# A change to a kernel

A Trainium2 kernel in Tile for eight cores. Each change is traced through the code before it is run; then its result is given, and at the end why.

## The inputs

From the reference program:

~~~python
kernel_name = 'mk_xattn_ffn_d1_seqx_r4_fa5268'
~~~

The reference program's inputs, by name, type and shape, before any split over the cores:

~~~text
x: bfloat16 [16, 512, 256]
ctx_768: bfloat16 [16, 1601, 192]
L0_xattn_Wq: bfloat16 [256, 256]
L0_xattn_Wk: bfloat16 [192, 256]
L0_xattn_Wv: bfloat16 [192, 256]
L0_xattn_Wo: bfloat16 [256, 256]
L0_xattn_bo: bfloat16 [256]
L0_ffn_w_gate: bfloat16 [704, 256]
L0_ffn_w_up: bfloat16 [704, 256]
L0_ffn_w_down: bfloat16 [256, 704]
~~~

## The kernel

This version passes the check below.

~~~python
from concourse import mybir
import concourse.bass as bass
from concourse.masks import make_identity
A = mybir.AluOpType
AF = mybir.ActivationFunctionType
AX = mybir.AxisListType
F32 = mybir.dt.float32
BF = mybir.dt.bfloat16
I32 = mybir.dt.int32
PSUM = bass.MemoryType.PSUM
B = 2
N = 512
M = 1601
NCH = 13
MT = 65
D = 256
C = 192
FF = 704
def input_shard_spec():
    core = ("core_a", "core_b", "hbm")
    return {"x": (core, None, None), "ctx_768": (core, None, None)}
class Kern:
    def __init__(self, tc, ins, outs):
        self.tc, self.nc, self.ins, self.out = tc, tc.nc, ins, outs[0]
    def quant(self, src, P, F, dst, pre, pool_tt):
        nc, w = self.nc, self.work
        nb = F // 16
        blk = lambda ap: ap.rearrange("p (b k) -> p b k", k=16)
        bc = lambda ap: ap.unsqueeze(2).to_broadcast([P, nb, 16])
        tt = nc.gpsimd.tensor_tensor if pool_tt else nc.vector.tensor_tensor
        am = w.tile([P, nb], F32, name="q_am", tag="q_am")
        sc = w.tile([P, nb], F32, name="q_sc", tag="q_sc")
        r = w.tile([P, nb], F32, name="q_r", tag="q_r")
        v = w.tile([P, F], F32, name="q_v", tag="q_v")
        e = w.tile([P, F], I32, name="q_e", tag="q_e", bufs=1)
        m = w.tile([P, F], BF, name="q_m", tag="q_m")
        t = w.tile([P, F], BF, name="q_t", tag="q_t")
        q = w.tile([P, F], BF, name="q_q", tag="q_q")
        nc.vector.tensor_reduce(out=am[:], in_=blk(src), axis=AX.X, op=A.max, apply_absolute_value=True)
        nc.vector.tensor_scalar(out=sc[:], in0=am[:], scalar1=pre / 6.0, scalar2=1e-12, op0=A.mult, op1=A.max)
        nc.vector.reciprocal(out=r[:], in_=sc[:])
        nc.vector.tensor_scalar(out=r[:], in0=r[:], scalar1=pre * (1.0 - 2.0 ** -20), scalar2=None, op0=A.mult)
        tt(out=blk(v[:]), in0=blk(src), in1=bc(r[:]), op=A.mult)
        nc.vector.tensor_scalar(out=e[:], in0=v[:].bitcast(I32), scalar1=0x7F800000, scalar2=None, op0=A.bitwise_and)
        nc.vector.tensor_scalar(out=m[:], in0=e[:].bitcast(F32), scalar1=1.0, scalar2=96.0, op0=A.max, op1=A.mult)
        tt(out=t[:], in0=v[:], in1=m[:], op=A.add)
        tt(out=q[:], in0=t[:], in1=m[:], op=A.subtract)
        tt(out=blk(dst), in0=blk(q[:]), in1=bc(sc[:]), op=A.mult)
    def consts(self):
        nc, k = self.nc, self.keep
        self.ident_b = k.tile([128, 128], BF, name="ident_b")
        self.ident_f = k.tile([128, 128], F32, name="ident_f")
        make_identity(nc, self.ident_b[:])
        make_identity(nc, self.ident_f[:])
        self.mhalf = k.tile([128, 4], F32, name="mhalf")
        nc.gpsimd.memset(self.mhalf[:], -0.5)
    def load(self):
        nc, k, ins = self.nc, self.keep, self.ins
        self.xs, self.cs = [], []
        for b in range(B):
            self.xs.append(k.tile([128, 4, D], BF, name=f"xs{b}"))
            self.cs.append(k.tile([128, NCH, C], BF, name=f"cs{b}"))
        self.wq_r = k.tile([128, 2, D], BF, name="wq_r")
        self.wk_r = k.tile([128, 2, D], BF, name="wk_r")
        self.wv = k.tile([128, 2, D], BF, name="wv")
        self.wo = k.tile([128, 2, D], BF, name="wo")
        self.bo = k.tile([128, D], BF, name="bo")
        def ld_x(b, eng):
            eng.dma_start(out=self.xs[b][:], in_=ins["x"][b].rearrange("(t p) d -> p t d", p=128))
        def ld_c(b, eng, eng2):
            src = ins["ctx_768"][b][0:1536].rearrange("(p c) k -> p c k", c=12)
            for i, e in ((0, eng), (1, eng2)):
                e.dma_start(out=self.cs[b][:, 6 * i:6 * i + 6, :], in_=src[:, 6 * i:6 * i + 6, :])
            eng2.dma_start(out=self.cs[b][0:MT, 12, :], in_=ins["ctx_768"][b][1536:M])
        ld_x(0, nc.sync)
        ld_c(0, nc.scalar, nc.sync)
        nc.scalar.dma_start(out=self.wk_r[:, 0, :], in_=ins["L0_xattn_Wk"][0:128])
        nc.scalar.dma_start(out=self.wk_r[0:64, 1, :], in_=ins["L0_xattn_Wk"][128:C])
        nc.sync.dma_start(out=self.wq_r[:], in_=ins["L0_xattn_Wq"][:, :].rearrange("(k p) e -> p k e", p=128))
        nc.scalar.dma_start(out=self.wv[:, 0, :], in_=ins["L0_xattn_Wv"][0:128])
        nc.scalar.dma_start(out=self.wv[0:64, 1, :], in_=ins["L0_xattn_Wv"][128:C])
        ld_x(1, nc.sync)
        ld_c(1, nc.sync, nc.sync)
        nc.sync.dma_start(out=self.wo[:], in_=ins["L0_xattn_Wo"][:, :].rearrange("(k p) e -> p k e", p=128))
        nc.sync.dma_start(out=self.bo[:], in_=ins["L0_xattn_bo"][:].unsqueeze(0).to_broadcast([128, D]))
        self.wg_r = k.tile([128, 6, D], BF, name="wg_r")
        self.wu_r = k.tile([128, 6, D], BF, name="wu_r")
        self.wd_r = k.tile([128, 2, FF], BF, name="wd_r")
        for t, nm in ((self.wg_r, "L0_ffn_w_gate"), (self.wu_r, "L0_ffn_w_up")):
            nc.sync.dma_start(out=t[:, 0:5, :], in_=ins[nm][0:640].rearrange("(i p) k -> p i k", p=128))
            nc.sync.dma_start(out=t[0:64, 5, :], in_=ins[nm][640:FF])
        nc.sync.dma_start(out=self.wd_r[:], in_=ins["L0_ffn_w_down"][:, :].rearrange("(i p) k -> p i k", p=128))
    def pads(self):
        nc, k = self.nc, self.keep
        self.wq = k.tile([128, 2, 16, 32], BF, name="wq")
        self.wk = k.tile([128, 2, 16, 32], BF, name="wk")
        nc.vector.memset(self.wk[:], 0.0)
        nc.vector.memset(self.wq[:], 0.0)
        nc.vector.tensor_copy(out=self.wk[:, 0, :, 0:16], in_=self.wk_r[:, 0, :].rearrange("p (h d) -> p h d", d=16))
        nc.vector.tensor_copy(out=self.wk[0:64, 1, :, 0:16], in_=self.wk_r[0:64, 1, :].rearrange("p (h d) -> p h d", d=16))
        for i in range(2):
            nc.vector.tensor_scalar(out=self.wq[:, i, :, 0:16], in0=self.wq_r[:, i, :].rearrange("p (h d) -> p h d", d=16),
                                    scalar1=0.25, scalar2=None, op0=A.mult)
        self.va = [k.tile([128, NCH, 16, 32], BF, name=f"va{b}") for b in range(B)]
        for b in range(B):
            nc.gpsimd.memset(self.va[b][:], 0.0)
            nc.gpsimd.memset(self.va[b][:, :, :, 16:17], 1.0)
    def ln(self, src, P, T, dst, tag):
        nc, w = self.nc, self.work
        st = w.tile([128, T, 6], F32, name="ln_st" + tag, tag="ln_st" + tag)
        mv = w.tile([128, T, 2], F32, name="ln_mv" + tag, tag="ln_mv" + tag)
        rs = w.tile([128, T], F32, name="ln_rs" + tag, tag="ln_rs" + tag)
        for t in range(T):
            nc.vector.bn_stats(out=st[:, t, :], in_=src(t))
        for t in range(T):
            nc.vector.bn_aggr(out=mv[:, t, :], in_=st[:, t, :])
        nc.vector.tensor_scalar(out=rs[:], in0=mv[:, :, 1], scalar1=1e-5, scalar2=None, op0=A.add)
        nc.gpsimd.tensor_tensor(out=rs[:], in0=rs[:], in1=self.mhalf[:, 0:T], op=A.pow)
        for t in range(T):
            nc.vector.tensor_scalar(out=dst(t), in0=src(t), scalar1=mv[:, t, 0:1], scalar2=rs[:, t:t + 1],
                                    op0=A.subtract, op1=A.mult)
    def evict(self, out, in_, i):
        if i % 2 and self.startup:
            self.nc.scalar.copy(out=out, in_=in_)
        else:
            self.nc.vector.tensor_copy(out=out, in_=in_)
    def ps_m(self, shape, dt):
        return self.psm.tile(shape, dt, name="pm", tag="m")
    def ps_big(self, shape, dt):
        return self.pss.tile(shape, dt, name="psb", tag="s")
    def prep(self, b):
        nc, k, w = self.nc, self.keep, self.work
        self.startup = b == 0
        xn = w.tile([128, 4, D], BF, name="xn", tag="xn", bufs=1)
        xT = w.tile([128, 2, N], BF, name="xT", tag="xT", bufs=1)
        self.ln(lambda t: self.xs[b][:, t, :], 128, 4, lambda t: xn[:, t, :], "1")
        cT0 = w.tile([128, M], BF, name="cT0", tag="cT0", bufs=1)
        cT1 = w.tile([64, M], BF, name="cT1", tag="cT1", bufs=1)
        n = 0
        for part, (dst, w0, pw) in enumerate(((cT0, 0, 128), (cT1, 128, 64))):
            for c0 in range(0, NCH, 8):
                cc = list(range(c0, min(NCH, c0 + 8)))
                ps = self.ps_m([128, 1024], BF)
                tot = 0
                for c in cc:
                    mm = 128 if c < 12 else MT
                    nc.tensor.transpose(ps[0:pw, (c - c0) * 128:(c - c0) * 128 + mm], self.cs[b][0:mm, c, w0:w0 + pw],
                                        self.ident_b[0:mm, 0:mm])
                    tot += mm
                self.evict(dst[0:pw, c0 * 128:c0 * 128 + tot], ps[0:pw, 0:tot], n)
                n += 1
        for kk in range(2):
            ps = self.ps_m([128, 1024], BF)
            for t in range(4):
                nc.tensor.transpose(ps[:, t * 128:(t + 1) * 128], xn[:, t, kk * 128:(kk + 1) * 128], self.ident_b[:])
            self.evict(xT[:, kk, :], ps[:, 0:N], n)
            n += 1
        self.kT[b], self.qT[b] = [], []
        for g in range(4):
            kt = k.tile([128, NCH * 128], BF, name=f"kT{b}{g}")
            nc.gpsimd.memset(kt[:, M:NCH * 128], 0.0)
            qt = k.tile([128, N], BF, name=f"qT{b}{g}")
            self.kT[b].append(kt)
            self.qT[b].append(qt)
            ps = self.ps_m([128, N], F32)
            for kk in range(2):
                nc.tensor.matmul(ps[:], lhsT=self.wq[:, kk, 4 * g:4 * g + 4, :], rhs=xT[:, kk, :], start=kk == 0, stop=kk == 1)
            self.evict(qt[:], ps[:], n)
            n += 1
            for m0 in range(0, M, 512):
                mm = min(512, M - m0)
                ps = self.ps_m([128, 512], F32)
                nc.tensor.matmul(ps[:, 0:mm], lhsT=self.wk[:, 0, 4 * g:4 * g + 4, :], rhs=cT0[:, m0:m0 + mm], start=True, stop=False)
                nc.tensor.matmul(ps[:, 0:mm], lhsT=self.wk[0:64, 1, 4 * g:4 * g + 4, :], rhs=cT1[:, m0:m0 + mm], start=False, stop=True)
                self.evict(kt[:, m0:m0 + mm], ps[:, 0:mm], n)
                n += 1
            if g == 0:
                for c in range(NCH):
                    mm = 128 if c < 12 else MT
                    ps = self.ps_m([128, 512], F32)
                    nc.tensor.matmul(ps[0:mm, 0:D], lhsT=cT0[:, c * 128:c * 128 + mm], rhs=self.wv[:, 0, :], start=True, stop=False)
                    nc.tensor.matmul(ps[0:mm, 0:D], lhsT=cT1[:, c * 128:c * 128 + mm], rhs=self.wv[0:64, 1, :], start=False, stop=True)
                    self.evict(self.va[b][0:mm, c, :, 0:16], ps[0:mm, 0:D].rearrange("p (h d) -> p h d", d=16), n)
                    n += 1
    def attn(self, b, after_group):
        nc, w = self.nc, self.work
        blocks = [(g, c, j) for g in range(4) for c in range(NCH) for j in range(4)]
        o = {}
        for u0 in range(0, len(blocks), 3):
            bl = blocks[u0:u0 + 3]
            s = self.pss.tile([128, 1536], F32, name="s", tag="s")
            p = self.pp.tile([128, 1536], BF, name="p", tag="p")
            for i, (g, c, j) in enumerate(bl):
                r = slice(32 * j, 32 * j + 32)
                nc.tensor.matmul(s[:, i * 512:(i + 1) * 512], lhsT=self.kT[b][g][r, c * 128:c * 128 + 128],
                                 rhs=self.qT[b][g][r, :], start=True, stop=True)
            pr = 128 if any(c < 12 for _, c, _ in bl) else MT
            nc.scalar.activation(out=p[0:pr, 0:512 * len(bl)], in_=s[0:pr, 0:512 * len(bl)], func=AF.Exp)
            done = []
            for i, (g, c, j) in enumerate(bl):
                mm = 128 if c < 12 else MT
                if g not in o:
                    o[g] = self.pso.tile([128, 512], F32, name="o", tag="o")
                nc.tensor.matmul(o[g][32 * j:32 * j + 32, :], lhsT=self.va[b][0:mm, c, 4 * g + j, :],
                                 rhs=p[0:mm, i * 512:(i + 1) * 512], start=c == 0, stop=c == NCH - 1)
                if c == NCH - 1 and j == 3:
                    done.append(g)
            for g in done:
                self.norm(b, g, o[g])
                after_group(g)
    def norm(self, b, g, o):
        nc, w = self.nc, self.work
        os = w.tile([128, 512], F32, name="os", tag="os", bufs=1)
        nc.vector.tensor_copy(out=os[:], in_=o[:])
        ps = self.ps_m([128, 512], F32)
        for t in range(4):
            nc.tensor.transpose(ps[:, t * 128:(t + 1) * 128], os[:, t * 128:(t + 1) * 128], self.ident_f[:])
        v = ps[:].rearrange("p (t h e) -> p t h e", t=4, h=4)
        rc = w.tile([128, 4, 4], F32, name="rc", tag="rc")
        nc.vector.reciprocal(out=rc[:], in_=v[:, :, :, 16])
        for t in range(4):
            nc.vector.tensor_tensor(out=self.on[b][:, t, 64 * g:64 * g + 64].rearrange("p (h d) -> p h d", d=16), in0=v[:, t, :, 0:16],
                                    in1=rc[:, t, :].unsqueeze(2).to_broadcast([128, 4, 16]), op=A.mult)
    def weights(self):
        nc, k, w = self.nc, self.keep, self.work
        self.wgT = k.tile([128, 2, FF], BF, name="wgT")
        self.wuT = k.tile([128, 2, FF], BF, name="wuT")
        self.wdT = k.tile([128, 6, D], BF, name="wdT")
        for src, dst in ((self.wg_r, self.wgT), (self.wu_r, self.wuT)):
            wq = src
            for i0, ni, P in ((0, 2, 128), (2, 2, 128), (4, 1, 128), (5, 1, 64)):
                self.quant(src[0:P, i0:i0 + ni, :].rearrange("p i k -> p (i k)"), P, ni * D,
                           wq[0:P, i0:i0 + ni, :].rearrange("p i k -> p (i k)"), 1.0, True)
            for kk in range(2):
                ps = self.ps_m([128, 1024], BF)
                for i in range(6):
                    P = 128 if i < 5 else 64
                    nc.tensor.transpose(ps[:, i * 128:i * 128 + P], wq[0:P, i, kk * 128:(kk + 1) * 128], self.ident_b[0:P, 0:P])
                nc.vector.tensor_copy(out=dst[:, kk, :], in_=ps[:, 0:FF])
        wq = self.wd_r
        for i in range(2):
            self.quant(self.wd_r[:, i, :], 128, FF, wq[:, i, :], 1.0, True)
        for c0, nch in ((0, 4), (4, 2)):
            ps = self.ps_m([128, 1024], BF)
            for c in range(c0, c0 + nch):
                P = 128 if c < 5 else 64
                for i in range(2):
                    nc.tensor.transpose(ps[0:P, (c - c0) * 256 + i * 128:(c - c0) * 256 + i * 128 + 128], wq[:, i, c * 128:c * 128 + P],
                                        self.ident_b[:])
            for c in range(c0, c0 + nch):
                P = 128 if c < 5 else 64
                nc.vector.tensor_copy(out=self.wdT[0:P, c, :], in_=ps[0:P, (c - c0) * 256:(c - c0) * 256 + 256])
    def ffn(self, b, t):
        nc, w = self.nc, self.work
        psb = self.ps_m([128, 1024], BF)
        for kk in range(2):
            nc.tensor.transpose(psb[:, kk * 128:(kk + 1) * 128], self.on[b][:, t, kk * 128:(kk + 1) * 128], self.ident_b[:])
        oT = w.tile([128, 2, 128], BF, name="oT", tag="oT")
        nc.vector.tensor_copy(out=oT[:].rearrange("p k n -> p (k n)"), in_=psb[:, 0:256])
        xb = w.tile([128, D], F32, name="xb", tag="xb")
        nc.gpsimd.tensor_tensor(out=xb[:], in0=self.xs[b][:, t, :], in1=self.bo[:], op=A.add)
        ps = self.ps_m([128, 512], F32)
        for kk in range(2):
            nc.tensor.matmul(ps[:, 0:D], lhsT=oT[:, kk, :], rhs=self.wo[:, kk, :], start=kk == 0, stop=kk == 1)
        x1 = w.tile([128, D], F32, name="x1", tag="x1")
        nc.vector.tensor_tensor(out=x1[:], in0=ps[:, 0:D], in1=xb[:], op=A.add)
        h0 = w.tile([128, D], F32, name="h0", tag="h0")
        self.ln(lambda _: x1[:], 128, 1, lambda _: h0[:], "2")
        hq = w.tile([128, D], BF, name="hq", tag="hq")
        self.quant(h0[:], 128, D, hq[:], 1.0, False)
        psb = self.ps_m([128, 1024], BF)
        for kk in range(2):
            nc.tensor.transpose(psb[:, kk * 128:(kk + 1) * 128], hq[:, kk * 128:(kk + 1) * 128], self.ident_b[:])
        hT = w.tile([128, 2, 128], BF, name="hT", tag="hT")
        nc.vector.tensor_copy(out=hT[:].rearrange("p k n -> p (k n)"), in_=psb[:, 0:256])
        h2 = w.tile([128, FF], F32, name="h2", tag="h2")
        for f0 in range(0, FF, 256):
            fw = min(256, FF - f0)
            ps = self.ps_m([128, 512], F32)
            for o0, wT in ((0, self.wgT), (256, self.wuT)):
                for kk in range(2):
                    nc.tensor.matmul(ps[:, o0:o0 + fw], lhsT=hT[:, kk, :], rhs=wT[:, kk, f0:f0 + fw], start=kk == 0, stop=kk == 1)
            th = w.tile([128, 256], F32, name="th", tag="th")
            nc.scalar.activation(out=th[:, 0:fw], in_=ps[:, 0:fw], func=AF.Tanh, scale=0.5)
            w1 = w.tile([128, 256], F32, name="w1", tag="w1")
            nc.vector.scalar_tensor_tensor(out=w1[:, 0:fw], in0=th[:, 0:fw], scalar=1.0, in1=ps[:, 0:fw], op0=A.add, op1=A.mult)
            nc.vector.tensor_tensor(out=h2[:, f0:f0 + fw], in0=w1[:, 0:fw], in1=ps[:, 256:256 + fw], op=A.mult)
        gq = w.tile([128, FF], BF, name="gq", tag="gq")
        self.quant(h2[:], 128, FF, gq[:], 0.5, False)
        psb = self.ps_m([128, 1024], BF)
        gT = w.tile([128, 6, 128], BF, name="gT", tag="gT", bufs=1)
        for i in range(6):
            P = 128 if i < 5 else 64
            nc.tensor.transpose(psb[0:P, i * 128:(i + 1) * 128], gq[:, i * 128:i * 128 + P], self.ident_b[:])
        nc.vector.tensor_copy(out=gT[:, 0:5, :].rearrange("p i n -> p (i n)"), in_=psb[:, 0:640])
        nc.vector.tensor_copy(out=gT[0:64, 5, :], in_=psb[0:64, 640:768])
        ps = self.ps_m([128, 512], F32)
        for i in range(6):
            P = 128 if i < 5 else 64
            nc.tensor.matmul(ps[:, 0:D], lhsT=gT[0:P, i, :], rhs=self.wdT[0:P, i, :], start=i == 0, stop=i == 5)
        nc.vector.tensor_tensor(out=self.mine[b][:, t, :], in0=ps[:, 0:D], in1=x1[:], op=A.add)
    def gather(self, b):
        nc, tc = self.nc, self.tc
        mine, every = self.mine[b], self.every[b]
        with tc.collective(replica_groups=[list(range(8))], shared_outs=[every[:]], sems=1) as cc:
            (recv,) = cc.sems
            cc.remote_dma_broadcast_einops(every[:], mine[:].rearrange("p t d -> p (t d)"), remote_sem=recv, repeat="R p f -> S p R f")
            cc.wait_inc(recv, 16, acquire=[every[:]])
        ov = self.out[:, :, :].rearrange("(r b) (t p) d -> b p r t d", b=B, p=128)[b]
        ev = every[:].rearrange("p r (t d) -> p r t d", t=4)
        for r in range(8):
            (nc.sync if r % 2 else nc.scalar).dma_start(out=ov[:, r], in_=ev[:, r])
    def run(self):
        tc = self.tc
        with (
            tc.tile_pool(name="keep", bufs=1) as self.keep,
            tc.tile_pool(name="work", bufs=2) as self.work,
            tc.tile_pool(name="pp", bufs=3) as self.pp,
            tc.tile_pool(name="pss", bufs=2, space=PSUM) as self.pss,
            tc.tile_pool(name="pso", bufs=1, space=PSUM) as self.pso,
            tc.tile_pool(name="psm", bufs=1, space=PSUM) as self.psm,
        ):
            k = self.keep
            self.kT, self.qT = {}, {}
            self.mine = [k.tile([128, 4, D], BF, name=f"mine{b}") for b in range(B)]
            self.on = [k.tile([128, 4, D], BF, name=f"on{b}") for b in range(B)]
            self.every = [k.tile([128, 8, 4 * D], BF, name=f"every{b}") for b in range(B)]
            self.load()
            self.consts()
            self.pads()
            self.prep(0)
            self.startup = False
            def ag0(g):
                if g == 0:
                    self.prep(1)
                if g == 1:
                    self.weights()
            def ag1(g):
                self.ffn(0, g)
            self.attn(0, ag0)
            self.attn(1, ag1)
            self.gather(0)
            for t in range(4):
                self.ffn(1, t)
            self.gather(1)
def kernel(tc, ins, outs):
    Kern(tc, ins, outs).run()
~~~

## The check

Each version is built for the chip and then run in the instruction-level simulator with its race detector on. The run must end, and the outputs must be finite and agree with the reference within bounds. A version can fail by a data race, a semaphore race, a deadlock, NaN or inf, wrong values, a read of memory that it has not written, or a refusal by the build. The simulator fills memory that was never written with NaN and refuses most reads of bytes that still belong to an earlier tile. Tile gives a tile its slot at its first write; tiles of one tag take their slots in the order in which the code first writes them, while other ready work may be reordered; a deadlock over slots is found when the kernel is built.

## Change 1, to the kernel above

~~~diff
--- before.py
+++ after.py
@@ -101,9 +101,8 @@
         for i in range(2):
             nc.vector.tensor_scalar(out=self.wq[:, i, :, 0:16], in0=self.wq_r[:, i, :].rearrange("p (h d) -> p h d", d=16),
                                     scalar1=0.25, scalar2=None, op0=A.mult)
-        self.va = [k.tile([128, NCH, 16, 32], BF, name=f"va{b}") for b in range(B)]
+        self.va = [k.tile([128, NCH, 16, 17], BF, name=f"va{b}") for b in range(B)]
         for b in range(B):
-            nc.gpsimd.memset(self.va[b][:], 0.0)
             nc.gpsimd.memset(self.va[b][:, :, :, 16:17], 1.0)
     def ln(self, src, P, T, dst, tag):
         nc, w = self.nc, self.work
@@ -119,137 +118,168 @@
         for t in range(T):
             nc.vector.tensor_scalar(out=dst(t), in0=src(t), scalar1=mv[:, t, 0:1], scalar2=rs[:, t:t + 1],
                                     op0=A.subtract, op1=A.mult)
-    def evict(self, out, in_, i):
-        if i % 2 and self.startup:
+    def evict(self, out, in_):
+        self.ev += 1
+        if self.ev % 2 and self.startup:
             self.nc.scalar.copy(out=out, in_=in_)
         else:
             self.nc.vector.tensor_copy(out=out, in_=in_)
     def ps_m(self, shape, dt):
-        return self.psm.tile(shape, dt, name="pm", tag="m")
-    def ps_big(self, shape, dt):
-        return self.pss.tile(shape, dt, name="psb", tag="s")
-    def prep(self, b):
-        nc, k, w = self.nc, self.keep, self.work
-        self.startup = b == 0
-        xn = w.tile([128, 4, D], BF, name="xn", tag="xn", bufs=1)
-        xT = w.tile([128, 2, N], BF, name="xT", tag="xT", bufs=1)
-        self.ln(lambda t: self.xs[b][:, t, :], 128, 4, lambda t: xn[:, t, :], "1")
-        cT0 = w.tile([128, M], BF, name="cT0", tag="cT0", bufs=1)
-        cT1 = w.tile([64, M], BF, name="cT1", tag="cT1", bufs=1)
-        n = 0
+        return self.psm_cur.tile(shape, dt, name="pm", tag="m")
+    def ctx_T(self, b):
+        nc, k = self.nc, self.keep
+        cT0, cT1 = self.cT[b] = (self.work.tile([128, M], BF, name="cT0", tag="cT0", bufs=1),
+                                 self.work.tile([64, M], BF, name="cT1", tag="cT1", bufs=1))
         for part, (dst, w0, pw) in enumerate(((cT0, 0, 128), (cT1, 128, 64))):
             for c0 in range(0, NCH, 8):
-                cc = list(range(c0, min(NCH, c0 + 8)))
                 ps = self.ps_m([128, 1024], BF)
                 tot = 0
-                for c in cc:
+                for c in range(c0, min(NCH, c0 + 8)):
                     mm = 128 if c < 12 else MT
                     nc.tensor.transpose(ps[0:pw, (c - c0) * 128:(c - c0) * 128 + mm], self.cs[b][0:mm, c, w0:w0 + pw],
                                         self.ident_b[0:mm, 0:mm])
                     tot += mm
-                self.evict(dst[0:pw, c0 * 128:c0 * 128 + tot], ps[0:pw, 0:tot], n)
-                n += 1
+                self.evict(dst[0:pw, c0 * 128:c0 * 128 + tot], ps[0:pw, 0:tot])
+                yield
+    def x_T(self, b):
+        nc, w = self.nc, self.work
+        xn = w.tile([128, 4, D], BF, name="xn", tag="xn", bufs=1)
+        self.xT[b] = w.tile([128, 2, N], BF, name="xT", tag="xT", bufs=1)
+        self.ln(lambda t: self.xs[b][:, t, :], 128, 4, lambda t: xn[:, t, :], "1")
+        yield
+        ps = self.ps_m([128, 1024], BF)
         for kk in range(2):
-            ps = self.ps_m([128, 1024], BF)
             for t in range(4):
-                nc.tensor.transpose(ps[:, t * 128:(t + 1) * 128], xn[:, t, kk * 128:(kk + 1) * 128], self.ident_b[:])
-            self.evict(xT[:, kk, :], ps[:, 0:N], n)
-            n += 1
-        self.kT[b], self.qT[b] = [], []
-        for g in range(4):
-            kt = k.tile([128, NCH * 128], BF, name=f"kT{b}{g}")
-            nc.gpsimd.memset(kt[:, M:NCH * 128], 0.0)
-            qt = k.tile([128, N], BF, name=f"qT{b}{g}")
-            self.kT[b].append(kt)
-            self.qT[b].append(qt)
-            ps = self.ps_m([128, N], F32)
-            for kk in range(2):
-                nc.tensor.matmul(ps[:], lhsT=self.wq[:, kk, 4 * g:4 * g + 4, :], rhs=xT[:, kk, :], start=kk == 0, stop=kk == 1)
-            self.evict(qt[:], ps[:], n)
-            n += 1
-            for m0 in range(0, M, 512):
-                mm = min(512, M - m0)
-                ps = self.ps_m([128, 512], F32)
-                nc.tensor.matmul(ps[:, 0:mm], lhsT=self.wk[:, 0, 4 * g:4 * g + 4, :], rhs=cT0[:, m0:m0 + mm], start=True, stop=False)
-                nc.tensor.matmul(ps[:, 0:mm], lhsT=self.wk[0:64, 1, 4 * g:4 * g + 4, :], rhs=cT1[:, m0:m0 + mm], start=False, stop=True)
-                self.evict(kt[:, m0:m0 + mm], ps[:, 0:mm], n)
-                n += 1
-            if g == 0:
-                for c in range(NCH):
-                    mm = 128 if c < 12 else MT
-                    ps = self.ps_m([128, 512], F32)
-                    nc.tensor.matmul(ps[0:mm, 0:D], lhsT=cT0[:, c * 128:c * 128 + mm], rhs=self.wv[:, 0, :], start=True, stop=False)
-                    nc.tensor.matmul(ps[0:mm, 0:D], lhsT=cT1[:, c * 128:c * 128 + mm], rhs=self.wv[0:64, 1, :], start=False, stop=True)
-                    self.evict(self.va[b][0:mm, c, :, 0:16], ps[0:mm, 0:D].rearrange("p (h d) -> p h d", d=16), n)
-                    n += 1
-    def attn(self, b, after_group):
-        nc, w = self.nc, self.work
-        blocks = [(g, c, j) for g in range(4) for c in range(NCH) for j in range(4)]
-        o = {}
-        for u0 in range(0, len(blocks), 3):
-            bl = blocks[u0:u0 + 3]
-            s = self.pss.tile([128, 1536], F32, name="s", tag="s")
-            p = self.pp.tile([128, 1536], BF, name="p", tag="p")
-            for i, (g, c, j) in enumerate(bl):
-                r = slice(32 * j, 32 * j + 32)
-                nc.tensor.matmul(s[:, i * 512:(i + 1) * 512], lhsT=self.kT[b][g][r, c * 128:c * 128 + 128],
-                                 rhs=self.qT[b][g][r, :], start=True, stop=True)
-            pr = 128 if any(c < 12 for _, c, _ in bl) else MT
-            nc.scalar.activation(out=p[0:pr, 0:512 * len(bl)], in_=s[0:pr, 0:512 * len(bl)], func=AF.Exp)
-            done = []
-            for i, (g, c, j) in enumerate(bl):
+                nc.tensor.transpose(ps[:, kk * 512 + t * 128:kk * 512 + (t + 1) * 128], xn[:, t, kk * 128:(kk + 1) * 128], self.ident_b[:])
+        self.evict(self.xT[b][:].rearrange("p k n -> p (k n)"), ps[:])
+        yield
+    def qk(self, b, g):
+        nc, k = self.nc, self.keep
+        cT0, cT1 = self.cT[b]
+        xT = self.xT[b]
+        kt = self.kT[b][g] = k.tile([128, NCH * 128], BF, name=f"kT{b}{g}")
+        qt = self.qT[b][g] = k.tile([128, N], BF, name=f"qT{b}{g}")
+        nc.gpsimd.memset(kt[:, M:NCH * 128], 0.0)
+        for m0 in range(0, M, 512):
+            mm = min(512, M - m0)
+            ps = self.ps_m([128, 512], F32)
+            nc.tensor.matmul(ps[:, 0:mm], lhsT=self.wk[:, 0, 4 * g:4 * g + 4, :], rhs=cT0[:, m0:m0 + mm], start=True, stop=False)
+            nc.tensor.matmul(ps[:, 0:mm], lhsT=self.wk[0:64, 1, 4 * g:4 * g + 4, :], rhs=cT1[:, m0:m0 + mm], start=False, stop=True)
+            self.evict(kt[:, m0:m0 + mm], ps[:, 0:mm])
+            yield
+        ps = self.ps_m([128, N], F32)
+        for kk in range(2):
+            nc.tensor.matmul(ps[:], lhsT=self.wq[:, kk, 4 * g:4 * g + 4, :], rhs=xT[:, kk, :], start=kk == 0, stop=kk == 1)
+        self.evict(qt[:], ps[:])
+        yield
+    def vproj(self, b):
+        nc = self.nc
+        cT0, cT1 = self.cT[b]
+        for c0 in range(0, NCH, 2):
+            nc2 = min(2, NCH - c0)
+            ps = self.ps_m([128, 512], F32)
+            for c in range(c0, c0 + nc2):
                 mm = 128 if c < 12 else MT
-                if g not in o:
-                    o[g] = self.pso.tile([128, 512], F32, name="o", tag="o")
-                nc.tensor.matmul(o[g][32 * j:32 * j + 32, :], lhsT=self.va[b][0:mm, c, 4 * g + j, :],
-                                 rhs=p[0:mm, i * 512:(i + 1) * 512], start=c == 0, stop=c == NCH - 1)
-                if c == NCH - 1 and j == 3:
-                    done.append(g)
-            for g in done:
-                self.norm(b, g, o[g])
-                after_group(g)
-    def norm(self, b, g, o):
-        nc, w = self.nc, self.work
-        os = w.tile([128, 512], F32, name="os", tag="os", bufs=1)
-        nc.vector.tensor_copy(out=os[:], in_=o[:])
+                o = (c - c0) * D
+                nc.tensor.matmul(ps[0:mm, o:o + D], lhsT=cT0[:, c * 128:c * 128 + mm], rhs=self.wv[:, 0, :], start=True, stop=False)
+                nc.tensor.matmul(ps[0:mm, o:o + D], lhsT=cT1[:, c * 128:c * 128 + mm], rhs=self.wv[0:64, 1, :], start=False, stop=True)
+            mm = 128 if c0 < 12 else MT
+            self.evict(self.va[b][0:mm, c0:c0 + nc2, :, 0:16].rearrange("p c h d -> p (c h) d"),
+                       ps[0:mm, 0:D * nc2].rearrange("p (h d) -> p h d", d=16))
+            yield
+    def phase(self, b, n0, W):
+        per = 512 // W
+        for sg in range(4 // per):
+            pairs = [(sg * per + gl, c) for c in range(NCH) for gl in range(per)]
+            for i in range(NCH):
+                for j in range(4):
+                    yield dict(b=b, n0=n0, W=W, j=j, pairs=pairs[i * per:(i + 1) * per], first=i == 0, last=i == NCH - 1, sg=sg)
+    def scores(self, un):
+        nc = self.nc
+        s = self.pss.tile([128, 1536], F32, name="s", tag="s")
+        for i, bk in enumerate(un):
+            r = slice(32 * bk["j"], 32 * bk["j"] + 32)
+            W = bk["W"]
+            for q, (g, c) in enumerate(bk["pairs"]):
+                nc.tensor.matmul(s[:, i * 512 + q * W:i * 512 + (q + 1) * W], lhsT=self.kT[bk["b"]][g][r, c * 128:c * 128 + 128],
+                                 rhs=self.qT[bk["b"]][g][r, bk["n0"]:bk["n0"] + W], start=True, stop=True)
+        return s
+    def exp(self, un, s):
+        p = self.pp.tile([128, 1536], BF, name="p", tag="p")
+        self.nc.scalar.activation(out=p[:, 0:512 * len(un)], in_=s[:, 0:512 * len(un)], func=AF.Exp)
+        return p
+    def av(self, un, p):
+        nc = self.nc
+        done = None
+        for i, bk in enumerate(un):
+            W, j, b = bk["W"], bk["j"], bk["b"]
+            per = 512 // W
+            for q, (g, c) in enumerate(bk["pairs"]):
+                mm = 128 if c < 12 else MT
+                gl = g % per
+                nc.tensor.matmul(self.o[32 * j:32 * j + 17, gl * W:(gl + 1) * W], lhsT=self.va[b][0:mm, c, 4 * g + j, :],
+                                 rhs=p[0:mm, i * 512 + q * W:i * 512 + (q + 1) * W], start=bk["first"] and q == 0, stop=c == NCH - 1,
+                                 skip_group_check=True)
+            if bk["last"] and j == 3:
+                done = bk
+                self.norm_a(bk)
+        return done
+    def norm_a(self, bk):
+        bk["os"] = os = self.work.tile([128, 512], F32, name="os", tag="os")
+        self.nc.vector.tensor_copy(out=os[:], in_=self.o[:])
+    def norm_b(self, bk):
+        nc, w, os = self.nc, self.work, bk["os"]
+        b, W, sg = bk["b"], bk["W"], bk["sg"]
         ps = self.ps_m([128, 512], F32)
         for t in range(4):
             nc.tensor.transpose(ps[:, t * 128:(t + 1) * 128], os[:, t * 128:(t + 1) * 128], self.ident_f[:])
         v = ps[:].rearrange("p (t h e) -> p t h e", t=4, h=4)
         rc = w.tile([128, 4, 4], F32, name="rc", tag="rc")
         nc.vector.reciprocal(out=rc[:], in_=v[:, :, :, 16])
-        for t in range(4):
-            nc.vector.tensor_tensor(out=self.on[b][:, t, 64 * g:64 * g + 64].rearrange("p (h d) -> p h d", d=16), in0=v[:, t, :, 0:16],
-                                    in1=rc[:, t, :].unsqueeze(2).to_broadcast([128, 4, 16]), op=A.mult)
-    def weights(self):
-        nc, k, w = self.nc, self.keep, self.work
+        nt = W // 128
+        per = 512 // W
+        for gl in range(per):
+            g = sg * per + gl
+            t0 = bk["n0"] // 128
+            for tl in range(nt):
+                i = gl * nt + tl
+                nc.vector.tensor_tensor(out=self.on[b][:, t0 + tl, 64 * g:64 * g + 64].rearrange("p (h d) -> p h d", d=16),
+                                        in0=v[:, i, :, 0:16], in1=rc[:, i, :].unsqueeze(2).to_broadcast([128, 4, 16]), op=A.mult)
+        yield
+    def w_quant(self):
+        for src in (self.wg_r, self.wu_r):
+            for i0, ni, P in ((0, 2, 128), (2, 2, 128), (4, 1, 128), (5, 1, 64)):
+                ap = src[0:P, i0:i0 + ni, :].rearrange("p i k -> p (i k)")
+                self.quant(ap, P, ni * D, ap, 1.0, True)
+                yield
+        for i in range(2):
+            self.quant(self.wd_r[:, i, :], 128, FF, self.wd_r[:, i, :], 1.0, True)
+            yield
+    def w_T(self):
+        nc, k = self.nc, self.keep
         self.wgT = k.tile([128, 2, FF], BF, name="wgT")
         self.wuT = k.tile([128, 2, FF], BF, name="wuT")
         self.wdT = k.tile([128, 6, D], BF, name="wdT")
         for src, dst in ((self.wg_r, self.wgT), (self.wu_r, self.wuT)):
-            wq = src
-            for i0, ni, P in ((0, 2, 128), (2, 2, 128), (4, 1, 128), (5, 1, 64)):
-                self.quant(src[0:P, i0:i0 + ni, :].rearrange("p i k -> p (i k)"), P, ni * D,
-                           wq[0:P, i0:i0 + ni, :].rearrange("p i k -> p (i k)"), 1.0, True)
             for kk in range(2):
                 ps = self.ps_m([128, 1024], BF)
                 for i in range(6):
                     P = 128 if i < 5 else 64
-                    nc.tensor.transpose(ps[:, i * 128:i * 128 + P], wq[0:P, i, kk * 128:(kk + 1) * 128], self.ident_b[0:P, 0:P])
+                    nc.tensor.transpose(ps[:, i * 128:i * 128 + P], src[0:P, i, kk * 128:(kk + 1) * 128], self.ident_b[0:P, 0:P])
                 nc.vector.tensor_copy(out=dst[:, kk, :], in_=ps[:, 0:FF])
-        wq = self.wd_r
-        for i in range(2):
-            self.quant(self.wd_r[:, i, :], 128, FF, wq[:, i, :], 1.0, True)
+                yield
         for c0, nch in ((0, 4), (4, 2)):
             ps = self.ps_m([128, 1024], BF)
             for c in range(c0, c0 + nch):
                 P = 128 if c < 5 else 64
                 for i in range(2):
-                    nc.tensor.transpose(ps[0:P, (c - c0) * 256 + i * 128:(c - c0) * 256 + i * 128 + 128], wq[:, i, c * 128:c * 128 + P],
-                                        self.ident_b[:])
-            for c in range(c0, c0 + nch):
-                P = 128 if c < 5 else 64
-                nc.vector.tensor_copy(out=self.wdT[0:P, c, :], in_=ps[0:P, (c - c0) * 256:(c - c0) * 256 + 256])
+                    nc.tensor.transpose(ps[0:P, (c - c0) * 256 + i * 128:(c - c0) * 256 + i * 128 + 128],
+                                        self.wd_r[:, i, c * 128:c * 128 + P], self.ident_b[:])
+            nf = 4 if c0 == 0 else 1
+            nc.vector.tensor_copy(out=self.wdT[:, c0:c0 + nf, :].rearrange("p c d -> p (c d)"), in_=ps[:, 0:256 * nf])
+            if c0:
+                nc.vector.tensor_copy(out=self.wdT[0:64, 5, :], in_=ps[0:64, 256:512])
+            yield
     def ffn(self, b, t):
         nc, w = self.nc, self.work
         psb = self.ps_m([128, 1024], BF)
@@ -259,6 +289,7 @@
         nc.vector.tensor_copy(out=oT[:].rearrange("p k n -> p (k n)"), in_=psb[:, 0:256])
         xb = w.tile([128, D], F32, name="xb", tag="xb")
         nc.gpsimd.tensor_tensor(out=xb[:], in0=self.xs[b][:, t, :], in1=self.bo[:], op=A.add)
+        yield
         ps = self.ps_m([128, 512], F32)
         for kk in range(2):
             nc.tensor.matmul(ps[:, 0:D], lhsT=oT[:, kk, :], rhs=self.wo[:, kk, :], start=kk == 0, stop=kk == 1)
@@ -268,11 +299,13 @@
         self.ln(lambda _: x1[:], 128, 1, lambda _: h0[:], "2")
         hq = w.tile([128, D], BF, name="hq", tag="hq")
         self.quant(h0[:], 128, D, hq[:], 1.0, False)
+        yield
         psb = self.ps_m([128, 1024], BF)
         for kk in range(2):
             nc.tensor.transpose(psb[:, kk * 128:(kk + 1) * 128], hq[:, kk * 128:(kk + 1) * 128], self.ident_b[:])
         hT = w.tile([128, 2, 128], BF, name="hT", tag="hT")
         nc.vector.tensor_copy(out=hT[:].rearrange("p k n -> p (k n)"), in_=psb[:, 0:256])
+        yield
         h2 = w.tile([128, FF], F32, name="h2", tag="h2")
         for f0 in range(0, FF, 256):
             fw = min(256, FF - f0)
@@ -280,6 +313,7 @@
             for o0, wT in ((0, self.wgT), (256, self.wuT)):
                 for kk in range(2):
                     nc.tensor.matmul(ps[:, o0:o0 + fw], lhsT=hT[:, kk, :], rhs=wT[:, kk, f0:f0 + fw], start=kk == 0, stop=kk == 1)
+            yield "hold"
             th = w.tile([128, 256], F32, name="th", tag="th")
             nc.scalar.activation(out=th[:, 0:fw], in_=ps[:, 0:fw], func=AF.Tanh, scale=0.5)
             w1 = w.tile([128, 256], F32, name="w1", tag="w1")
@@ -287,61 +321,130 @@
             nc.vector.tensor_tensor(out=h2[:, f0:f0 + fw], in0=w1[:, 0:fw], in1=ps[:, 256:256 + fw], op=A.mult)
         gq = w.tile([128, FF], BF, name="gq", tag="gq")
         self.quant(h2[:], 128, FF, gq[:], 0.5, False)
+        yield
         psb = self.ps_m([128, 1024], BF)
-        gT = w.tile([128, 6, 128], BF, name="gT", tag="gT", bufs=1)
+        gT = w.tile([128, 6, 128], BF, name="gT", tag="gT")
         for i in range(6):
             P = 128 if i < 5 else 64
             nc.tensor.transpose(psb[0:P, i * 128:(i + 1) * 128], gq[:, i * 128:i * 128 + P], self.ident_b[:])
         nc.vector.tensor_copy(out=gT[:, 0:5, :].rearrange("p i n -> p (i n)"), in_=psb[:, 0:640])
         nc.vector.tensor_copy(out=gT[0:64, 5, :], in_=psb[0:64, 640:768])
+        yield
         ps = self.ps_m([128, 512], F32)
         for i in range(6):
             P = 128 if i < 5 else 64
             nc.tensor.matmul(ps[:, 0:D], lhsT=gT[0:P, i, :], rhs=self.wdT[0:P, i, :], start=i == 0, stop=i == 5)
         nc.vector.tensor_tensor(out=self.mine[b][:, t, :], in0=ps[:, 0:D], in1=x1[:], op=A.add)
-    def gather(self, b):
+        yield
+    def gather(self, b, t0, nt):
         nc, tc = self.nc, self.tc
-        mine, every = self.mine[b], self.every[b]
+        mine, every = self.mine[b][:, t0:t0 + nt, :], self.every.tile([128, 8, nt * D], BF, name=f"every{b}{t0}")
         with tc.collective(replica_groups=[list(range(8))], shared_outs=[every[:]], sems=1) as cc:
             (recv,) = cc.sems
-            cc.remote_dma_broadcast_einops(every[:], mine[:].rearrange("p t d -> p (t d)"), remote_sem=recv, repeat="R p f -> S p R f")
+            cc.remote_dma_broadcast_einops(every[:], mine.rearrange("p t d -> p (t d)"), remote_sem=recv, repeat="R p f -> S p R f")
             cc.wait_inc(recv, 16, acquire=[every[:]])
         ov = self.out[:, :, :].rearrange("(r b) (t p) d -> b p r t d", b=B, p=128)[b]
-        ev = every[:].rearrange("p r (t d) -> p r t d", t=4)
+        ev = every[:].rearrange("p r (t d) -> p r t d", t=nt)
         for r in range(8):
-            (nc.sync if r % 2 else nc.scalar).dma_start(out=ov[:, r], in_=ev[:, r])
+            nc.sync.dma_start(out=ov[:, r, t0:t0 + nt], in_=ev[:, r])
+    def drain(self, gen):
+        for _ in gen:
+            pass
+    def main(self):
+        nc = self.nc
+        stream = []
+        for b, n0, W in ((0, 0, 512), (1, 0, 256), (1, 256, 128), (1, 384, 128)):
+            stream += list(self.phase(b, n0, W))
+        units = [stream[i:i + 3] for i in range(0, len(stream), 3)]
+        queue = []
+        state = dict(hold=None, active=[])
+        def chain(*gens):
+            for g in gens:
+                yield from g
+        def step():
+            if state["hold"] is not None:
+                g = state["hold"]
+            else:
+                while len(state["active"]) < 2 and queue:
+                    state["active"].append(queue.pop(0))
+                if not state["active"]:
+                    return
+                g = state["active"].pop(0)
+            try:
+                r = next(g)
+            except StopIteration:
+                state["hold"] = None
+                step()
+                return
+            if r == "hold":
+                state["hold"] = g
+            else:
+                state["hold"] = None
+                state["active"].append(g)
+        queue.append(chain(self.vproj(0), *[self.qk(0, g) for g in range(1, 4)], self.x_T(1), self.ctx_T(1),
+                           *[self.qk(1, g) for g in range(4)], self.vproj(1), self.w_T()))
+        wq = self.w_quant()
+        ss = {0: self.scores(units[0]), 1: self.scores(units[1])}
+        for u, un in enumerate(units):
+            p = self.exp(un, ss.pop(u))
+            if u + 2 < len(units):
+                ss[u + 2] = self.scores(units[u + 2])
+            done = self.av(un, p)
+            if done is not None:
+                if u == len(units) - 1:
+                    return done
+                self.drain(self.norm_b(done))
+                if done["b"] == 0 and done["sg"] == 3:
+                    queue += [self.ffn(0, t) for t in range(4)]
+                    queue.append(self.gath_gen(0, 0, 4))
+                if done["b"] == 1 and done["n0"] == 0 and done["sg"] == 1:
+                    queue += [chain(self.ffn(1, 0)), chain(self.ffn(1, 1)), self.gath_gen(1, 0, 2)]
+                if done["n0"] == 256:
+                    queue += [chain(self.ffn(1, 2))]
+            else:
+                step()
+            if u % 6 == 5:
+                next(wq, None)
+            if u == len(units) - 2:
+                while state["active"] or queue:
+                    step()
+    def gath_gen(self, b, t0, nt):
+        yield
+        yield
+        self.gather(b, t0, nt)
     def run(self):
         tc = self.tc
         with (
             tc.tile_pool(name="keep", bufs=1) as self.keep,
             tc.tile_pool(name="work", bufs=2) as self.work,
             tc.tile_pool(name="pp", bufs=3) as self.pp,
-            tc.tile_pool(name="pss", bufs=2, space=PSUM) as self.pss,
+            tc.tile_pool(name="every", bufs=1) as self.every,
             tc.tile_pool(name="pso", bufs=1, space=PSUM) as self.pso,
             tc.tile_pool(name="psm", bufs=1, space=PSUM) as self.psm,
         ):
             k = self.keep
-            self.kT, self.qT = {}, {}
+            self.ev = 0
+            self.kT, self.qT, self.cT, self.xT = [{}, {}], [{}, {}], {}, {}
             self.mine = [k.tile([128, 4, D], BF, name=f"mine{b}") for b in range(B)]
             self.on = [k.tile([128, 4, D], BF, name=f"on{b}") for b in range(B)]
-            self.every = [k.tile([128, 8, 4 * D], BF, name=f"every{b}") for b in range(B)]
+            self.o = self.pso.tile([128, 512], F32, name="o")
             self.load()
             self.consts()
+            self.nc.vector.memset(self.o[:], 0.0)
             self.pads()
-            self.prep(0)
+            self.startup = True
+            with tc.tile_pool(name="pst", bufs=6, space=PSUM) as self.psm_cur:
+                self.drain(self.ctx_T(0))
+                self.drain(self.x_T(0))
+                self.drain(self.qk(0, 0))
             self.startup = False
-            def ag0(g):
-                if g == 0:
-                    self.prep(1)
-                if g == 1:
-                    self.weights()
-            def ag1(g):
-                self.ffn(0, g)
-            self.attn(0, ag0)
-            self.attn(1, ag1)
-            self.gather(0)
-            for t in range(4):
-                self.ffn(1, t)
-            self.gather(1)
+            self.psm_cur = self.psm
+            with tc.tile_pool(name="pss", bufs=2, space=PSUM, reuse_waits="tile") as self.pss:
+                with tc.manual_schedule(engines={mybir.EngineType.PE, mybir.EngineType.Activation}):
+                    done = self.main()
+            with tc.tile_pool(name="pst2", bufs=6, space=PSUM, reuse_waits="tile") as self.psm_cur:
+                self.drain(self.norm_b(done))
+                self.drain(self.ffn(1, 3))
+                self.gather(1, 2, 2)
 def kernel(tc, ins, outs):
     Kern(tc, ins, outs).run()
~~~

### Trace

1. Hunks in order.
- `pads`: `va` narrows from 32 to 17 columns per head. The full `memset(self.va[b][:], 0.0)` goes; only column 16 is set.
- `evict`: alternates on `self.ev` instead of a passed index.
- `ps_m`: draws from `psm_cur`.
- `prep` splits into generators `ctx_T`, `x_T`, `qk`, `vproj`. `vproj` puts two chunks in one bank.
- `attn` splits into `phase`, `scores`, `exp`, `av` over one fixed PSUM tile `self.o`. `norm` splits into `norm_a` and `norm_b`; `os` goes to two slots.
- `weights` splits into `w_quant` and `w_T`; `ffn` gains yields and `"hold"`; `gT` goes to two slots.
- `gather` works on ranges of t, with new `every` tiles.
- `main` interleaves the work; `run` opens `pst`, `pss`, `pst2` in turn.

2. PSUM banks. `pso` holds 1 and `psm` 1. `pst` holds 6, closed before `pss`, whose two tiles of 6144 bytes take 3 banks each, 6 in all. `pst2` then takes 6. Every phase totals 8 of 8 banks, so it fits.

3. SBUF. Large keep items: kT 26624, va 2·13·16·17·2 = 14144, cs 9984, qT 8192, raw FFN weights 8960, transposed ones 8704, `mine` and `on` 8192. With the rest, keep is about 98400 bytes. `every` is 16384 + 8192 + 8192 = 32768, pp is 9216, and work about 58000 with quant tiles sized for F=704. The total is about 198400 bytes against roughly 208 KiB usable, more than 5 KiB clear.

4. Do the 17-column stationary operands leave holes in `o`? `av` writes partitions 32j to 32j+16. `norm_a` copies all 128 partitions, so rows 17 to 31 of each quadrant need a writer. `self.nc.vector.memset(self.o[:], 0.0)` supplies zeros, and the matmuls never name those rows. The Trainium skill's PSUM page says that bits on inactive partitions of a quadrant are set while their data stays untouched. The rows stay zero.

5. Accumulation for W=256: `start=bk["first"] and q == 0`. The first block of j has pairs (g0,c0), (g1,c0). q=0 clears the bits of the bank in quadrant j and writes columns 0:256. q=1 writes 256:512 with clear bits and so overwrites. For W=128, four column ranges follow the same pattern. The j values use different quadrants, so one start does not clear another's bits.

6. Stream: the phases give 208 + 104 + 52 + 52 = 416 blocks, or 139 units, the last with two blocks. Group ends fall on blocks 51, 103, 155, 207, 259, 311, 363, 415, that is units 17, 34, 51, 69, 86, 103, 121, 138.

7. Is `qk(0,1)` early enough? The chain takes one step per unit: `vproj(0)` has 7 yields (u=0..6), and `qk(0,1)` has 4 + 1 (u=7..11). Block 52 sits in unit 17, scored at u=15. kT[0][1] and qT[0][1] exist by then. For b=1, chain steps 0 to 54 reach the end of `vproj(1)` near u=57; scores(69) is issued at u=67. `w_T` runs around u=58 to 63, its down part at u=62 and 63, after the tenth `next(wq, None)` at u=59. These orders hold.

8. Who writes `va[0]` before the first `av`? In `run`, the drain calls before `main` are `self.drain(self.ctx_T(0))`, `self.drain(self.x_T(0))` and `self.drain(self.qk(0, 0))`. None is `vproj(0)`. In `main`, `queue.append(chain(self.vproj(0), ...` only builds a generator; its body runs at the first `next` in `step()`.

9. Run u=0 by hand. `p = self.exp(un, ss.pop(u))`, then scores(2), then `done = self.av(un, p)`. Unit 0 is c=0, j=0,1,2 of g=0. Each matmul takes `lhsT=self.va[b][0:mm, c, 4 * g + j, :]`, that is va[0][0:128, 0, j, 0:17]. Only after this comes `step()` in the `else` branch, whose first trip evicts chunks 0 and 1 into `va[0][0:128, 0:2, :, 0:16]`.

10. Could dependency tracking put that eviction ahead of the matmul anyway? The matmul is traced first, so the later eviction into the same bytes is a write after a read and must wait for it. The manual schedule of PE also keeps `av` before the projection matmuls. No schedule closes the gap.

11. Do the bytes hold anything? The removed `nc.gpsimd.memset(self.va[b][:], 0.0)` used to write them. The remaining memset names only `[:, :, :, 16:17]`. Columns 0 to 15 for heads 0, 1 and 2 of chunk 0 have no writer before the read. `va` lies in the bufs=1 keep pool under its own tag, so no earlier tile supplies data. The memory is NaN-filled, and the read is of never-written bytes.

12. Middle trip, u=1: blocks (c=0, j=3), (c=1, j=0), (c=1, j=1). Chunks 0 and 1 were traced at the end of u=0, so these reads are sound. Chunk 12 is written at u=6 and read from block 48, unit 16. For b=1, `vproj(1)` ends well before unit 69. The gap is unit 0 alone.

13. Remaining place: `psm` has one slot; suppose `norm_b` at a group end fell inside an ffn `"hold"`. Its transposes would then wait for the Tanh and vector reads of the older `pm` tile. Tanh stands behind exp(u+1), whose scores are already ahead of those transposes on PE. No cycle shows. The builder's handling of `reuse_waits="tile"` and `manual_schedule` is not printed.

14. Weighing. The certain fault is the first attention-value matmul, which reads `va[0]` chunk 0 before `vproj(0)` has written it, with the zero fill gone. It arises in the first unit on every schedule. NaN in `o` and the outputs would be its consequence, so E is the near alternative. The forecast is a read of never-written memory, with hold-related deadlock a lesser possibility.

Verdict before the run: it reads memory that it has not written, or goes out of bounds (chance of passing: 4 in 100).

### Result

The version read memory that it had not written, or went out of bounds.

~~~text
concourse.bass_interp.WorkerFailure: Worker process crashed during simulation: 1 (exit code 1), 2 (exit code 1), 3 (exit code 1), 4 (exit code 1), 5 (exit code 1), 6 (exit code 1), 7 (exit code 1), 8 (exit code 1)
Worker 1 raised RuntimeError: Attempt to read data for sbuf tensor va0_170 (id: 27) accessed memory that's partially uninitialized
(The other workers' errors are in this exception's `raised`, and on stderr.)
~~~

## Trying a fix

Steps 8, 9 and 11 found this fault. The message's `va0_170` is `va[0]`, name `va0` with a suffix. It is called partially uninitialized, which fits column 16 being set and columns 0 to 15 not. A repair must trace the first trip of `vproj(0)` before `av` of unit 0.

~~~diff
--- before.py
+++ after.py
@@ -382,5 +382,7 @@
                 state["hold"] = None
                 state["active"].append(g)
-        queue.append(chain(self.vproj(0), *[self.qk(0, g) for g in range(1, 4)], self.x_T(1), self.ctx_T(1),
+        v0 = self.vproj(0)
+        next(v0)
+        queue.append(chain(v0, *[self.qk(0, g) for g in range(1, 4)], self.x_T(1), self.ctx_T(1),
                            *[self.qk(1, g) for g in range(4)], self.vproj(1), self.w_T()))
         wq = self.w_quant()
~~~

Chunks 0 and 1 are now written before unit 0, and chunks 2 and 3 at u=0, ahead of their first read at u=2. The chain moves only one step forward: the down part of `w_T` falls at u=61 and 62, still after the tenth quantization at u=59. Draining all of `vproj(0)` early would break that order. No tile is added. A second fault in the accumulation, the hold or the gathers may have been hidden. Chance of passing: 80 in 100.

The patched version passed the check.

The run confirms that with one early `next(v0)` no unwritten read is reported and the outputs agree; the patched version was not run on a chip. The patch cures the fault: the projection that `av` needs is now traced first. It adds a little order, since PE now takes that pair ahead of the first scores. The same `next` could stand in `run` after `qk(0, 0)`, under `pst`.

## Why change 1 failed

The deciding rule is Tile's dependency tracking: a read traced before a write to the same bytes stays ahead of it, so the late eviction cannot help.

In the earlier kernel `prep` evicted all 13 chunks before `attn`, and the zero fill stood beneath them.

A chip would be harmed: by the code's order the matmul multiplies whatever SBUF holds. With the zero fill kept, head values of zero would enter while the ones column still counted (not run).

The trace in hindsight. Steps 8 to 11 decided it and hold. Step 12 limits the gap to unit 0; the recount agrees, with chunk 2 evicted at u=1 and first read in block 8, unit 2. The recounted 416 blocks, group-end units and chain steps match. Step 13 left the hold path open, with `reuse_waits` and `manual_schedule` unprinted. The patched version keeps that path and passes, so the build and the simulator find no deadlock there.

To carry over. When a change turns a producer into a queued generator, run the loop's trips by hand, the first above all, and check that each consumer is traced after the `next` that writes the bytes it reads. A kept initial fill only turns an unwritten read into a wrong value.
